# A change to a kernel

A Trainium2 kernel in Tile for eight cores. Each change is traced through the code before it is run; then its result is given, and at the end why.

## The reference

~~~python
import numpy as np
import jax
import jax.numpy as jnp
def _softmax(x, axis=-1):
    return jax.nn.softmax(x, axis=axis)
def _gelu(x):
    return jax.nn.gelu(x, approximate=True)
def _silu(x):
    return jax.nn.silu(x)
def _sigmoid(x):
    return jax.nn.sigmoid(x)
def _layernorm(x, axis=-1, eps=1e-05):
    m = jnp.mean(x, axis=axis, keepdims=True)
    v = jnp.var(x, axis=axis, keepdims=True)
    return (x - m) / jnp.sqrt(v + eps)
def _scatter_add(tgt, idx, src, axis=0):
    return tgt.at[idx].add(src)
def _segment_sum(src, seg, n):
    return jax.ops.segment_sum(src, seg, n)
kernel_name = 'mk_adaln_d1_jaxref_r4_23281b'
def setup_float32(seed: int=0):
    np.random.seed(seed)
    _w = jnp.asarray
    def _L0_attn_setup():
        import jax, jax.numpy as jnp
        import numpy as np
        B, T, C = (64, 64, 256)
        N_HEAD, HEAD_SIZE, KV_RANK = (16, 64, 128)
        BLOCK_SIZE = 64
        key = jax.random.key(0)
        ks = jax.random.split(key, 5)
        HD = N_HEAD * HEAD_SIZE
        def init(k, shape):
            fan_in = shape[0]
            bound = 1.0 / np.sqrt(fan_in)
            return jax.random.uniform(k, shape, jnp.float32, -bound, bound)
        return {'x': jax.random.normal(ks[0], (B, T, C), jnp.float32), 'w_kv_down': init(ks[1], (C, KV_RANK)), 'w_kv_up': init(ks[2], (KV_RANK, 2 * HD)), 'w_q': init(ks[3], (C, HD)), 'w_out': init(ks[4], (HD, C))}
    _L0_attn_in = _L0_attn_setup()
    def _L0_ffn_setup():
        import jax, jax.numpy as jnp
        import numpy as np
        E, K, D, F = (8, 2, 256, 1024)
        EPS = 1e-06
        B, S = (2, 256)
        key = jax.random.key(0)
        ks = jax.random.split(key, 6)
        s_in = 1.0 / np.sqrt(D)
        s_mid = 1.0 / np.sqrt(F)
        return {'x': jax.random.normal(ks[0], (B, S, D), dtype=jnp.float32), 'Wg': jax.random.normal(ks[1], (D, E), dtype=jnp.float32) * s_in, 'gamma': jnp.ones((E, D), dtype=jnp.float32), 'beta': jnp.zeros((E, D), dtype=jnp.float32), 'W1': jax.random.normal(ks[2], (E, D, F), dtype=jnp.float32) * s_in, 'b1': jnp.zeros((E, F), dtype=jnp.float32), 'W2': jax.random.normal(ks[3], (E, F, D), dtype=jnp.float32) * s_mid, 'b2': jnp.zeros((E, D), dtype=jnp.float32)}
    _L0_ffn_in = _L0_ffn_setup()
    _L0_c = _w((lambda *s: np.random.randn(*s).astype(np.float32) * 0.05)(4, 256))
    _L0_wmod = _w((lambda *s: np.random.randn(*s).astype(np.float32) * 0.05)(256, 6 * 256) * 256 ** (-0.5))
    _d = {'L0_attn_x': _L0_attn_in['x'], 'L0_attn_w_kv_down': _L0_attn_in['w_kv_down'], 'L0_attn_w_kv_up': _L0_attn_in['w_kv_up'], 'L0_attn_w_q': _L0_attn_in['w_q'], 'L0_attn_w_out': _L0_attn_in['w_out'], 'L0_ffn_Wg': _L0_ffn_in['Wg'], 'L0_ffn_gamma': _L0_ffn_in['gamma'], 'L0_ffn_beta': _L0_ffn_in['beta'], 'L0_ffn_W1': _L0_ffn_in['W1'], 'L0_ffn_b1': _L0_ffn_in['b1'], 'L0_ffn_W2': _L0_ffn_in['W2'], 'L0_ffn_b2': _L0_ffn_in['b2'], 'L0_c': _L0_c, 'L0_wmod': _L0_wmod}
    _x0 = _d['L0_attn_x']
    _d['L0_attn_x'] = jax.random.normal(jax.random.fold_in(jax.random.key(0), 1), (4, 1024, 256), dtype=_x0.dtype)
    del _x0
    return _d
def reference_float32(L0_attn_x, L0_attn_w_kv_down, L0_attn_w_kv_up, L0_attn_w_q, L0_attn_w_out, L0_ffn_Wg, L0_ffn_gamma, L0_ffn_beta, L0_ffn_W1, L0_ffn_b1, L0_ffn_W2, L0_ffn_b2, L0_c, L0_wmod):
    def _L0_attn_ref(x, w_kv_down, w_kv_up, w_q, w_out):
        import jax, jax.numpy as jnp
        import numpy as np
        B, T, C = (64, 64, 256)
        N_HEAD, HEAD_SIZE, KV_RANK = (16, 64, 128)
        BLOCK_SIZE = 64
        Bx, Tx, Cx = x.shape
        HD = N_HEAD * HEAD_SIZE
        latent_kv = x @ w_kv_down
        kv = latent_kv @ w_kv_up
        k, v = (kv[..., :HD], kv[..., HD:])
        k = k.reshape(Bx, Tx, N_HEAD, HEAD_SIZE)
        v = v.reshape(Bx, Tx, N_HEAD, HEAD_SIZE)
        q = (x @ w_q).reshape(Bx, Tx, N_HEAD, HEAD_SIZE)
        scale = HEAD_SIZE ** (-0.5)
        att = jnp.einsum('bqhd,bkhd->bhqk', q, k) * scale
        causal = jnp.tril(jnp.ones((Tx, Tx), dtype=bool))
        att = jnp.where(causal, att, -jnp.inf)
        att = jax.nn.softmax(att, axis=-1)
        y = jnp.einsum('bhqk,bkhd->bqhd', att, v)
        y = y.reshape(Bx, Tx, HD)
        return y @ w_out
    def _L0_ffn_ref(x, Wg, gamma, beta, W1, b1, W2, b2):
        import jax, jax.numpy as jnp
        import numpy as np
        E, K, D, F = (8, 2, 256, 1024)
        EPS = 1e-06
        B, S = (2, 256)
        orig_shape = x.shape
        xf = x.reshape(-1, orig_shape[-1])
        scores = xf @ Wg
        w, idx = jax.lax.top_k(scores, K)
        w = jax.nn.softmax(w, axis=-1)
        mu = jnp.mean(xf, axis=-1, keepdims=True)
        var = jnp.var(xf, axis=-1, keepdims=True)
        xhat = (xf - mu) * jax.lax.rsqrt(var + EPS)
        normed = xhat[None, :, :] * gamma[:, None, :] + beta[:, None, :]
        h = jax.nn.relu(jnp.einsum('end,edf->enf', normed, W1) + b1[:, None, :])
        out = jnp.einsum('enf,efd->end', h, W2) + b2[:, None, :] + xf[None, :, :]
        cw = jnp.sum(w[..., None] * jax.nn.one_hot(idx, E, dtype=w.dtype), axis=1)
        y = jnp.einsum('ne,end->nd', cw, out)
        return y.reshape(orig_shape)
    x = L0_attn_x
    mod = (_silu(L0_c) @ L0_wmod).reshape(L0_c.shape[0], 6, 1, -1)
    sa, ca, ga, sb, cb, gb = (mod[:, 0], mod[:, 1], mod[:, 2], mod[:, 3], mod[:, 4], mod[:, 5])
    ga = (2 * (ga >= 0) - 1) * jnp.maximum(jnp.abs(ga), 0.25)
    gb = (2 * (gb >= 0) - 1) * jnp.maximum(jnp.abs(gb), 0.25)
    h = _layernorm(x, axis=-1) * (1 + ca) + sa
    x = x + ga * _L0_attn_ref(h, L0_attn_w_kv_down, L0_attn_w_kv_up, L0_attn_w_q, L0_attn_w_out)
    h = _layernorm(x, axis=-1) * (1 + cb) + sb
    x = x + gb * _L0_ffn_ref(h, L0_ffn_Wg, L0_ffn_gamma, L0_ffn_beta, L0_ffn_W1, L0_ffn_b1, L0_ffn_W2, L0_ffn_b2)
    return x
_drawn_inputs = setup_float32
def setup_float32(seed=0):
    import zlib
    import numpy as np
    out = dict(_drawn_inputs(seed))
    spreads = {'L0_ffn_gamma': (1.0, 0.6),
     'L0_ffn_beta': (0.0, 2.0),
     'L0_ffn_b1': (0.0, 2.0),
     'L0_ffn_b2': (0.0, 2.0)}
    factors = {'L0_attn_w_kv_down': 8.0,
     'L0_attn_w_kv_up': 8.0,
     'L0_attn_w_q': 8.0,
     'L0_attn_w_out': 8.0,
     'L0_ffn_Wg': 6.883,
     'L0_ffn_W1': 8.0,
     'L0_ffn_W2': 6.395}
    for name, (base, spread) in spreads.items():
        noise = np.random.default_rng([zlib.crc32(name.encode()), seed]).standard_normal(out[name].shape)
        drawn = base * np.exp(spread * noise) if base else spread * noise
        out[name] = jnp.asarray(drawn.astype(out[name].dtype))
    for name, factor in factors.items():
        out[name] = (out[name] * factor).astype(out[name].dtype)
    return out
def setup_inputs():
    return {k: jnp.asarray(v).astype(jnp.bfloat16) for k, v in setup_float32(0).items()}
def reference(**inputs):
    out = reference_float32(**{k: v.astype(jnp.float32) for k, v in inputs.items()})
    return jax.tree.map(lambda v: v.astype(jnp.bfloat16), out)
~~~

## The kernel

This version passes the check below. Parts that the changes do not touch are left out, as marked.

~~~python
from contextlib import ExitStack
import numpy as np
import concourse.bass as bass
import concourse.tile as tile
from concourse import mybir
F32 = mybir.dt.float32
F16 = mybir.dt.float16
BF = mybir.dt.bfloat16
U32 = mybir.dt.uint32
AF = mybir.ActivationFunctionType
ALU = mybir.AluOpType
AXX = mybir.AxisListType.X
P = 128
C = 112
def input_shard_spec():
    return {
        "L0_attn_x": (("core_a", "core_b"), None, None),
        "L0_c": (("core_a", "core_b"), None),
    }
def kernel(tc, ins, outs):
    nc = tc.nc
    x = ins["L0_attn_x"]
# ... lines 23 to 28 left out
    for a in range(64):
        pat[a, 0:P] = 1.0 if a == 0 else np.where(np.arange(P) // 2 == a, 32768.0, 0.0)
        pat[a, P:2 * P] = 0.0 if a == 0 else np.where(np.arange(P) % 64 < a, -32768.0, 0.0)
    pat_d = nc.inline_tensor(pat, name="pat_d")
    flag_np = np.ones((8, P), np.float32)
# ... lines 34 to 36 left out
    with es:
        sb = es.enter_context(tc.sbuf_pool(name="const", bufs=1))
        ps = es.enter_context(tc.psum_pool(name="ps", bufs=1))
        def psS(name):
            return ps.tile([P, 512], F32, name=name, tag="S", bufs=4)
        def psT(name):
            return ps.tile([P, 512], F32, name=name, tag="T", bufs=2)
        bankY = ps.tile([P, 512], F32, name="bankY")
        bankM = ps.tile([P, 512], F32, name="bankM")
        turn = {"Y": 0, "M": 0}
        def psY(name):
            turn["Y"] ^= 1
            return bankY[:, 256 * turn["Y"]:256 * turn["Y"] + 256]
        def psM(name, dt=F32):
            turn["M"] ^= 1
            v = bankM[:, 256 * turn["M"]:256 * turn["M"] + 256]
            return v if dt == F32 else v.bitcast(dt)
        es1 = ExitStack()
        at = es1.enter_context(tc.sbuf_pool(name="attn", bufs=1))
        es2 = ExitStack()
        fr = es2.enter_context(tc.sbuf_pool(name="front", bufs=1, side="right"))
        xs_t = [fr.tile([P, 2, 256], BF, name=f"xs{i}") for i in range(4)]
        wmod = fr.tile([P, 2, 1536], BF, name="wmod")
        wq = fr.tile([P, 2, 1024], BF, name="wq")
        wup = fr.tile([P, 2048], BF, name="wup")
        wdn = fr.tile([P, 2, 128], BF, name="wdn")
        vec = sb.tile([P, P], BF, name="vec")
        idf = sb.tile([P, P], F32, name="idf")
        flag = sb.tile([P, 1], F32, name="flag")
        patt = sb.tile([P, 2 * P], F16, name="patt")
        wo = at.tile([P, 8, 256], BF, name="wo")
        wg = sb.tile([P, 2, 8], BF, name="wg")
        b2 = sb.tile([8, 256], BF, name="b2")
        xo = sb.tile([P, 4, 256], BF, name="xo")
        tri = sb.tile([P, P], F16, name="tri")
# ... lines 72 to 85 left out
        def late_loads():
            nc.sync.dma_start(out=xs_t[1][:], in_=x[0, bass.ds(par + 255, 256), :].rearrange("(k p) c -> p k c", p=P))
            nc.sync.dma_start(out=wmod[:, :, 512:1536], in_=ins["L0_wmod"][:, 512:1536].rearrange("(k p) f -> p k f", p=P))
            nc.sync.dma_start(out=wo[:], in_=ins["L0_attn_w_out"].rearrange("(k p) f -> p k f", p=P))
            for i in range(2, 4):
                nc.sync.dma_start(out=xs_t[i][:], in_=x[0, bass.ds(par + (256 * i - 1), 256), :].rearrange("(k p) c -> p k c", p=P))
            nc.sync.dma_start(
                out=xo[:],
                in_=x[0].rearrange("(i r two) c -> r i two c", two=2, r=P)[:, :, bass.ds(par, 1), :].rearrange("r i o c -> r i (o c)"),
            )
            nc.sync.dma_start(out=tri[:], in_=tri_d[:, :])
            nc.sync.dma_start(out=wg[:], in_=ins["L0_ffn_Wg"].rearrange("(k p) f -> p k f", p=P))
            nc.sync.dma_start(out=b2[:], in_=ins["L0_ffn_b2"][:, :])
        wsrc = fr.tile([P, 512], F16, name="wsrc")
        nc.vector.memset(wsrc[:], 0.0)
        idh = sb.tile([P, P], F16, name="idh")
        idb = sb.tile([P, P], BF, name="idb")
        ones = sb.tile([P, P], F16, name="ones")
# ... lines 104 to 106 left out
        mhalf = sb.tile([P, 4], F32, name="mhalf")
        nc.gpsimd.memset(mhalf[:], -0.5)
        neg = sb.tile([P, 512], BF, name="neg")
# ... lines 110 to 112 left out
        iot = sb.tile([P, 8], F32, name="iot")
        nc.gpsimd.iota(iot[:], pattern=[[1, 8]], base=0, channel_multiplier=0, allow_small_or_imprecise_dtypes=True)
        iotC = sb.tile([P, C], F16, name="iotC")
        nc.gpsimd.iota(iotC[:], pattern=[[1, C]], base=-1024, channel_multiplier=0, allow_small_or_imprecise_dtypes=True)
        Pt = at.tile([P, 4, 1024], BF, name="Pt")
        nc.gpsimd.memset(Pt[:, :, 0:64], 0.0)
        def rstd(dst, var, eps):
            nc.gpsimd.tensor_scalar(out=dst, in0=var, scalar1=eps, scalar2=None, op0=ALU.add)
            nc.gpsimd.tensor_tensor(out=dst, in0=dst, in1=mhalf[:, 0:dst.shape[-1]], op=ALU.pow)
# ... lines 122 to 128 left out
        vT = sb.tile([P, 98], F32, name="vT")
        nc.vector.tensor_copy(vT[:], pv[:, 0:98])
        sc = sb.tile([P, 2], F32, name="sc")
# ... lines 132 to 134 left out
        scb = sb.tile([P, 2], F16, name="scb")
# ... lines 136 to 140 left out
        modc = sb.tile([P, 4], F32, name="modc")
        nc.vector.tensor_copy(modc[:, 0:2], pm[:, 0:2])
        nc.vector.tensor_scalar(out=modc[:, 2:4], in0=pm[:, 2:4], scalar1=1.0, scalar2=None, op0=ALU.add)
        modr = sb.tile([P, 4, 256], F32, name="modr")
        ga, sbm, cbm, gb = (modr[:, j, :] for j in range(4))
        wog = at.tile([P, 8, 256], F16, name="wog")
        b2g = sb.tile([8, 256], F16, name="b2g")
        scr = sb.tile([P, 2, P], F16, name="scr")
        def mod_row(j):
            def f():
                s0 = (512, 768, 1024, 1280)[j]
                if j == 0:
                    for k in range(2):
                        nc.gpsimd.tensor_copy(scr[:, k, :], scb[:, k:k + 1].to_broadcast([P, P]))
                pr = psM("pr")
                for k in range(2):
                    nc.tensor.matmul(pr[:], scr[:, k, :], wmod[:, k, s0:s0 + 256], start=(k == 0), stop=(k == 1))
                if j in (0, 3):
                    sg = at.tile([P, 256], F32, name="sg")
                    nc.vector.tensor_scalar(out=sg[:], in0=pr[:], scalar1=0.0, scalar2=2.0, op0=ALU.is_ge, op1=ALU.mult)
                    nc.scalar.activation(modr[:, j, :], pr[:], AF.Abs)
                    nc.gpsimd.tensor_scalar(out=modr[:, j, :], in0=modr[:, j, :], scalar1=0.25, scalar2=None, op0=ALU.max)
                    nc.vector.scalar_tensor_tensor(out=modr[:, j, :], in0=sg[:], scalar=-1.0, in1=modr[:, j, :], op0=ALU.add, op1=ALU.mult)
                elif j == 2:
                    nc.vector.tensor_scalar(out=modr[:, j, :], in0=pr[:], scalar1=1.0, scalar2=None, op0=ALU.add)
                else:
                    nc.scalar.copy(modr[:, j, :], pr[:])
                if j == 0:
                    for k in range(8):
                        nc.gpsimd.tensor_tensor(out=wog[:, k, :], in0=wo[:, k, :], in1=ga, op=ALU.mult)
                if j == 3:
                    nc.gpsimd.tensor_tensor(out=b2g[:], in0=b2[:], in1=modr[0:8, 3, :], op=ALU.mult)
            return f
        KP = at.tile([P, 8, 1024], F16, name="KP")
        ka = at.tile([P, 16, 1024], F16, name="ka")
        V = at.tile([P, 8, 16, 65], F16, name="V")
        nc.gpsimd.memset(V[:, 1:8, :, 64:65], 1.0)
        qab = [at.tile([P, 8, P], F16, name=f"qa{n}") for n in range(3)]
        for n in range(3):
            nc.vector.tensor_copy(qab[n][64:128, :, :], patt[64:128, P:2 * P].unsqueeze(1).to_broadcast([64, 8, P]))
        QPs, qas, ysbs = {}, {}, {}
        def front(i):
            xs = xs_t[i]
            xn = fr.tile([P, 2, 256], F16, name="xn", bufs=2)
            hT = fr.tile([P, 2, 256], F16, name="hT", bufs=2)
            lat = fr.tile([P, 256], F16, name="lat", bufs=2)
            QP = at.tile([P, 8, P], F16, name="QP", bufs=2)
            QPs[i] = QP
            for hf in range(2):
                qas[i, hf] = qab[(2 * i + hf) % 3]
            def f0():
                st = fr.tile([P, 2, 6], F32, name="st", bufs=2)
                mv = fr.tile([P, 2, 2], F32, name="mv", bufs=2)
                rs = fr.tile([P, 2], F32, name="rs", bufs=2)
                for k in range(2):
                    nc.vector.bn_stats(st[:, k, :], xs[:, k, :])
                    nc.vector.bn_aggr(mv[:, k, :], st[:, k, :])
                rstd(rs[:], mv[:, :, 1], 1e-5)
                for k in range(2):
                    nc.vector.tensor_scalar(out=xn[:, k, :], in0=xs[:, k, :], scalar1=mv[:, k, 0:1], scalar2=rs[:, k:k + 1],
                                            op0=ALU.subtract, op1=ALU.mult)
                for k in range(2):
                    o = 256 * i + 128 * k
                    (nc.vector if i == 0 else nc.gpsimd).tensor_copy(
                        ka[64:128, :, o:o + 128], patt[64:128, 0:P].unsqueeze(1).to_broadcast([64, 16, P]))
            def f1():
                pt = psM("pt", F16)
                for c in range(2):
                    for k in range(2):
                        nc.tensor.transpose(pt[:, 256 * c + 128 * k:256 * c + 128 * k + 128], xn[:, k, 128 * c:128 * c + 128], idh[:])
                nc.vector.tensor_scalar(out=hT[:, 0, :], in0=pt[:, 0:256], scalar1=modc[:, 2:3], scalar2=modc[:, 0:1], op0=ALU.mult, op1=ALU.add)
                nc.scalar.activation(hT[:, 1, :], pt[:, 256:512], AF.Identity, bias=modc[:, 1:2], scale=modc[:, 3:4])
            def f2():
                pl = psM("pl")
                for c in range(2):
                    nc.tensor.matmul(pl[:], wdn[:, c, :], hT[:, c, :], start=(c == 0), stop=(c == 1))
                nc.scalar.copy(lat[:], pl[:])
            def fq(g):
                def f():
                    hTo = [hT[:, c, :].rearrange("p (n two) -> p n two", two=2)[:, :, 1] for c in range(2)]
                    pq = psS("pq")
                    for hq in range(4):
                        hp = 4 * g + hq
                        for c in range(2):
                            nc.tensor.matmul(pq[:, 128 * hq:128 * hq + 128], wq[:, c, 128 * hp:128 * hp + 128], hTo[c], start=(c == 0), stop=(c == 1))
                    nc.scalar.mul(QP[:, 4 * g:4 * g + 4, :].rearrange("p h q -> p (h q)"), pq[:], 0.125)
                return f
            def qdma(hf):
                def f():
                    for s in range(2):
                        nc.sync.dma_start(out=qas[i, hf][0:64, s::2, :], in_=QP[64 * s:64 * s + 64, 4 * hf:4 * hf + 4, :])
                return f
            def fk(g):
                def f():
                    pk = psS("pk")
                    for hq in range(2):
                        hp = 2 * g + hq
                        nc.tensor.matmul(pk[:, 256 * hq:256 * hq + 256], wup[:, 128 * hp:128 * hp + 128], lat[:], start=True, stop=True)
                    nc.scalar.copy(KP[:, 2 * g:2 * g + 2, 256 * i:256 * i + 256], pk[:].rearrange("p (h t) -> p h t", h=2))
                    if g % 2 == 1:
                        for s in range(2):
                            nc.sync.dma_start(out=ka[0:64, 4 * (g - 1) + s:4 * g + 4:2, 256 * i:256 * i + 256],
                                              in_=KP[64 * s:64 * s + 64, 2 * g - 2:2 * g + 2, 256 * i:256 * i + 256])
                return f
            def fv(k, n):
                def f():
                    kb = 2 * i + k
                    pvv = psS("pvv")
                    nc.tensor.matmul(pvv[:], lat[:, 128 * k:128 * k + 128], wup[:, 1024 + 512 * n:1536 + 512 * n], start=True, stop=True)
                    src = pvv[:].rearrange("p (h d) -> p h d", d=64)
                    if kb == 0:
                        nc.scalar.activation(V[:, kb, 8 * n:8 * n + 8, 0:64], src, AF.Copy, scale=flag[:, 0:1])
                        if n == 0:
                            nc.vector.tensor_scalar(out=V[:, 0, :, 64], in0=ones[:, 0:16], scalar1=flag[:, 0:1], scalar2=None, op0=ALU.mult)
                    else:
                        nc.scalar.copy(V[:, kb, 8 * n:8 * n + 8, 0:64], src)
                return f
            return [f0, f1, f2, fk(0), fk(1), fq(0), fk(2), fk(3), fq(1), qdma(0)], [qdma(1)] + [fv(k, n) for n in range(2) for k in range(2)]
        def maxp(i, hf):
            n = 256 * (i + 1)
            st = {}
            def pair(j):
                def f():
                    QP = QPs[i]
                    if j == 0:
                        st["mg"] = at.tile([P, 8], F32, name="mg", bufs=2)
                        st["ma"] = at.tile([P, 8], F32, name="ma", bufs=2)
                    mg, ma = st["mg"], st["ma"]
                    hp = 4 * hf + j
                    banks = [(0, n)] if n <= 512 else [(0, n - 512), (n - 512, 512)]
                    for bi, (n0, w) in enumerate(banks):
                        sm = [psS("sm0"), psS("sm1")]
                        for s in range(2):
                            nc.tensor.matmul(sm[s][:, 0:w], QP[64 * s:64 * s + 64, hp, :],
                                             KP[64 * s:64 * s + 64, hp, n0:n0 + w], start=True, stop=True)
                        for s in range(2):
                            h = 2 * j + s
                            if bi + 1 < len(banks):
                                nc.vector.tensor_reduce(out=ma[:, h:h + 1], in_=sm[s][:, 0:w], axis=AXX, op=ALU.max)
                            else:
                                jk = at.tile([P, 512], BF, name="jk", bufs=1)
                                nc.vector.tensor_tensor_reduce(out=jk[:, 0:w], in0=sm[s][:, 0:w], in1=neg[:, 512 - w:512], scale=1.0,
                                                               scalar=(-3e38 if len(banks) == 1 else ma[:, h:h + 1]),
                                                               op0=ALU.add, op1=ALU.max, accum_out=mg[:, h:h + 1])
                return f
            def fin():
                pmt = psM("pmt")
                nc.tensor.transpose(pmt[0:8, 0:128], st["mg"][:], idf[:])
                mt = at.tile([8, P], F16, name="mt", bufs=2)
                nc.vector.tensor_scalar(out=mt[:], in0=pmt[0:8, 0:128], scalar1=-1.0, scalar2=None, op0=ALU.mult)
                nc.sync.dma_start(out=qas[i, hf][64:65, :, :].rearrange("o h t -> o (h t)"), in_=mt[:])
            return [pair(j) for j in range(4)] + [fin]
        slot = [0]
        pend = []
        def attn_steps(i, hf):
            if hf == 0:
                ysbs[i] = at.tile([P, 1024], F16, name="ysb", bufs=2)
# ... lines 298 to 300 left out
            def step(hx):
                def f():
                    qa = qas[i, hf]
                    segs = [(2 * i + 1, 64)] + [(kb, 128) for kb in range(2 * i + 1)]
                    banks = [segs[0:4], segs[4:]] if i > 1 else [segs]
                    s0 = slot[0]
                    slot[0] = (slot[0] + per) % 4
                    off = 64
                    for bank in banks:
                        sT = psT("sT")
                        col = 0
                        for u in range(per):
                            hl = hx + u
                            h = 8 * hf + hl
                            for kb, w in bank:
                                kk = slice(128 * kb, 128 * kb + 128)
                                if kb == 2 * i + 1:
                                    nc.tensor.matmul(sT[:, col:col + 64], ka[:, h, kk], qa[:, hl, 64:128], start=True, stop=True)
                                elif kb == 2 * i:
                                    nc.tensor.matmul(sT[:, col:col + 64], ka[:, h, kk], qa[:, hl, 0:64], start=True, stop=True)
                                    nc.tensor.matmul(sT[:, col + 64:col + 128], ka[0:65, h, kk], qa[0:65, hl, 64:128], start=True, stop=True)
                                else:
                                    nc.tensor.matmul(sT[:, col:col + 128], ka[0:65, h, kk], qa[0:65, hl, :], start=True, stop=True)
                                col += w
                        wid = col // per
                        if per == 1:
                            nc.scalar.activation(Pt[:, s0, off:off + wid], sT[:, 0:wid], AF.Exp)
                        else:
                            nc.scalar.activation(Pt[:, s0:s0 + per, off:off + wid], sT[:, 0:col].rearrange("p (u w) -> p u w", u=per), AF.Exp)
                        off += wid
                    def pvmm():
                        for u in range(per):
                            hl = hx + u
                            h = 8 * hf + hl
                            g = hl // 3
                            g0, gn = 3 * g, min(3, 8 - 3 * g)
                            if hl == g0:
                                yps[g] = psY("yp")
                            yp = yps[g]
                            c0 = 65 * (hl - g0)
                            for n, kb in enumerate([2 * i + 1] + list(range(2 * i + 1))):
                                nc.tensor.matmul(yp[:, c0:c0 + 65], Pt[:, s0 + u, 128 * n:128 * n + 128], V[:, kb, h, :],
                                                 start=(n == 0), stop=(n == 2 * i + 1))
                            if hl == g0 + gn - 1:
                                yv = yp[:, 0:65 * gn].rearrange("p (h d) -> p h d", d=65)
                                rl = at.tile([P, 3], F32, name="rl", bufs=3)
                                nc.vector.reciprocal(rl[:, 0:gn], yv[:, :, 64])
                                h0 = 512 * hf + 64 * g0
                                nc.vector.tensor_tensor(out=ysb[:, h0:h0 + 64 * gn].rearrange("p (h d) -> p h d", d=64), in0=yv[:, :, 0:64],
                                                        in1=rl[:, 0:gn].unsqueeze(2).to_broadcast([P, gn, 64]), op=ALU.mult)
                    while pend:
                        pend.pop(0)()
                    pend.append(pvmm)
                return f
            return [step(hx) for hx in range(0, 8, per)]
        def flush():
            while pend:
                pend.pop(0)()
        rr = sb.tile([P, 4, 256], F32, name="rr")
        xh = sb.tile([P, 4, 256], F16, name="xh")
        csum = sb.tile([P, 8], F32, name="csum")
        cwh = sb.tile([P, 4, 8], F16, name="cwh")
        selh = sb.tile([P, 4, 8], F16, name="selh")
        posm = sb.tile([P, 4, 8], F32, name="posm")
        cwT = sb.tile([8, 4, P], F16, name="cwT")
        mine = sb.tile([P, 4, 256], BF, name="mine")
        def wg_colsum():
            pg = psM("pgs")
            for c in range(2):
                nc.tensor.matmul(pg[:, 0:8], ones[:], wg[:, c, :], start=(c == 0), stop=(c == 1))
            nc.vector.tensor_copy(csum[:], pg[:, 0:8])
        def post(i):
            st_ = {}
            def p0():
                yT = sb.tile([P, 8, P], F16, name="yT", bufs=1)
                st_["yT"] = yT
                for g in range(2):
                    pyt = psM("pyt", F16)
                    for c in range(4):
                        nc.tensor.transpose(pyt[:, 128 * c:128 * c + 128], ysbs[i][:, 512 * g + 128 * c:512 * g + 128 * c + 128], idh[:])
                    nc.scalar.copy(yT[:, 4 * g:4 * g + 4, :].rearrange("p c q -> p (c q)"), pyt[:])
            def p1():
                po = psM("po")
                yT = st_["yT"]
                for c in range(8):
                    nc.tensor.matmul(po[:], yT[:, c, :], wog[:, c, :], start=(c == 0), stop=(c == 7))
                x2 = sb.tile([P, 256], F32, name="x2", bufs=2)
                xf = sb.tile([P, 256], F32, name="xf", bufs=2)
                nc.vector.tensor_tensor(out=x2[:], in0=po[:], in1=xo[:, i, :], op=ALU.add)
                st = sb.tile([P, 6], F32, name="st2", bufs=2)
                mv = sb.tile([P, 2], F32, name="mv2", bufs=2)
                mv3 = sb.tile([P, 2], F32, name="mv3", bufs=2)
                rs = sb.tile([P, 1], F32, name="rs2", bufs=2)
                rs3 = sb.tile([P, 1], F32, name="rs3", bufs=2)
                sd3 = sb.tile([P, 1], F32, name="sd3", bufs=2)
                nc.vector.bn_stats(st[:], x2[:])
                nc.vector.bn_aggr(mv[:], st[:])
                rstd(rs[:], mv[:, 1:2], 1e-5)
                nc.vector.scalar_tensor_tensor(out=xf[:], in0=x2[:], scalar=mv[:, 0:1], in1=cbm, op0=ALU.subtract, op1=ALU.mult)
                nc.vector.scalar_tensor_tensor(out=xf[:], in0=xf[:], scalar=rs[:, 0:1], in1=sbm, op0=ALU.mult, op1=ALU.add)
                st3 = sb.tile([P, 6], F32, name="st3", bufs=2)
                nc.vector.bn_stats(st3[:], xf[:])
                nc.vector.bn_aggr(mv3[:], st3[:])
                rstd(rs3[:], mv3[:, 1:2], 1e-6)
                nc.vector.tensor_scalar(out=xh[:, i, :], in0=xf[:], scalar1=mv3[:, 0:1], scalar2=rs3[:, 0:1], op0=ALU.subtract, op1=ALU.mult)
                nc.vector.reciprocal(sd3[:], rs3[:])
                nc.gpsimd.tensor_tensor(out=rr[:, i, :], in0=xf[:], in1=gb, op=ALU.mult)
                nc.gpsimd.tensor_tensor(out=rr[:, i, :], in0=rr[:, i, :], in1=x2[:], op=ALU.add)
                st_["mv3"], st_["sd3"] = mv3, sd3
            def p2():
                mv3, sd3 = st_["mv3"], st_["sd3"]
                pxt = psM("pxt", F16)
                for c in range(2):
                    nc.tensor.transpose(pxt[:, 128 * c:128 * c + 128], xh[:, i, 128 * c:128 * c + 128], idh[:])
                xhT = sb.tile([P, 256], F16, name="xhT", bufs=2)
                nc.scalar.copy(xhT[:], pxt[:, 0:256])
                st_["xhT"] = xhT
            def p3():
# ... lines 419 to 422 left out
                tmp8 = sb.tile([P, 8], F32, name="tmp8", bufs=2)
                scr8 = sb.tile([P, 8], F32, name="scr8", bufs=2)
                top = sb.tile([P, 8], F32, name="top", bufs=2)
                tix = sb.tile([P, 8], U32, name="tix", bufs=2)
                tixf = sb.tile([P, 2], F32, name="tixf", bufs=2)
                dw = sb.tile([P, 1], F32, name="dw", bufs=2)
                w12 = sb.tile([P, 2], F32, name="w12", bufs=2)
                oh = sb.tile([P, 2, 8], F32, name="oh", bufs=2)
# ... lines 431 to 454 left out
        def load_w(pool, e):
            w1 = pool.tile([P, 2, 1024], BF, name=f"w1_{e}")
            w2 = pool.tile([P, 8, 256], BF, name=f"w2_{e}")
            ws[e] = (w1, w2)
            return [lambda: nc.sync.dma_start(out=w1[:], in_=ins["L0_ffn_W1"][e].rearrange("(k p) f -> p k f", p=P)),
                    lambda: nc.sync.dma_start(out=w2[:], in_=ins["L0_ffn_W2"][e].rearrange("(k p) f -> p k f", p=P))]
        def dispatch(b):
            pool = sb if b == 0 else fp[0]
            Sel = sb.tile([P, 2, 8, C], F16, name="Sel", bufs=1)
            nT = pool.tile([P, 8, 2, C], F16, name="nT")
            SelT = pool.tile([C, 8, 2, P], F16, name="SelT")
            cws = sb.tile([C, 8], F32, name="cws", bufs=2)
            Sels[b], ns[b], SelTs[b], cwss[b] = Sel, nT, SelT, cws
            def dsel(eg):
                def f():
                    for t in range(2):
                        for e in range(4 * eg, 4 * eg + 4):
                            nc.vector.tensor_scalar(out=Sel[:, t, e, :], in0=iotC[:], scalar1=posm[:, 2 * b + t, e:e + 1], scalar2=None, op0=ALU.is_equal)
                return f
            def dg(eg, c):
                def f():
                    pgt = psT("pgt")
                    for t in range(2):
                        nc.tensor.matmul(pgt[:, 0:4 * C], xh[:, 2 * b + t, 128 * c:128 * c + 128],
                                         Sel[:, t, 4 * eg:4 * eg + 4, :].rearrange("p e j -> p (e j)"), start=(t == 0), stop=(t == 1))
                    for q in range(4):
                        e = 4 * eg + q
                        gcol, bcol = vT[:, 2 + 2 * e + c:3 + 2 * e + c], vT[:, 18 + 2 * e + c:19 + 2 * e + c]
                        if q % 2:
                            nc.scalar.activation(nT[:, e, c, :], pgt[:, C * q:C * q + C], AF.Identity, bias=bcol, scale=gcol)
                        else:
                            nc.vector.tensor_scalar(out=nT[:, e, c, :], in0=pgt[:, C * q:C * q + C], scalar1=gcol, scalar2=bcol, op0=ALU.mult, op1=ALU.add)
                return f
            def dt(eq):
                def f():
                    pst = psM("pst", F16)
                    for q in range(2):
                        for t in range(2):
                            nc.tensor.transpose(pst[0:C, 256 * q + 128 * t:256 * q + 128 * t + 128], Sel[:, t, 2 * eq + q, :], idh[:])
                    dst = SelT[:, 2 * eq:2 * eq + 2, :, :].rearrange("p e t q -> p (e t q)")
                    if eq % 2:
                        nc.scalar.copy(dst, pst[0:C, :])
                    else:
                        nc.vector.tensor_copy(dst, pst[0:C, :])
                return f
            def dw():
                pcw = psM("pcw")
                for e in range(8):
                    for t in range(2):
                        nc.tensor.matmul(pcw[0:C, e:e + 1], Sel[:, t, e, :], cwh[:, 2 * b + t, e:e + 1], start=(t == 0), stop=(t == 1))
                nc.vector.tensor_copy(cws[:], pcw[0:C, 0:8])
                pct = psM("pct", F16)
                for t in range(2):
                    nc.tensor.transpose(pct[0:8, 128 * t:128 * t + 128], cwh[:, 2 * b + t, :], idh[:])
                nc.vector.tensor_copy(cwT[:, 2 * b:2 * b + 2, :].rearrange("p t q -> p (t q)"), pct[0:8, 0:256])
            return [dsel(0), dg(0, 0), dg(0, 1), dsel(1), dg(1, 0), dg(1, 1), dw, dt(0), dt(1), dt(2), dt(3)]
        def ffn(b):
            nT, SelT, cws = ns[b], SelTs[b], cwss[b]
            ysl = sb.tile([C, 8, 256], F16, name="ysl", bufs=1)
            hids = {}
            def l1(e):
                def f():
                    w1, w2 = ws[e]
                    hid = sb.tile([P, 8, C], F16, name="hid", bufs=2)
                    hids[e] = hid
                    for g in range(2):
                        ph = psS("ph")
                        for q in range(4):
                            fi = 4 * g + q
                            for c in range(2):
                                nc.tensor.matmul(ph[:, C * q:C * q + C], w1[:, c, 128 * fi:128 * fi + 128], nT[:, e, c, :], start=(c == 0), stop=(c == 1))
                        for q in range(4):
                            fi = 4 * g + q
                            bcol = vT[:, 34 + 8 * e + fi:35 + 8 * e + fi]
                            if q % 2 == 0:
                                nc.scalar.activation(hid[:, fi, :], ph[:, C * q:C * q + C], AF.Relu, bias=bcol)
                            else:
                                nc.vector.tensor_scalar(out=hid[:, fi, :], in0=ph[:, C * q:C * q + C], scalar1=bcol, scalar2=0.0, op0=ALU.add, op1=ALU.max)
                return f
            def l2(e):
                def f():
                    w1, w2 = ws[e]
                    pa = psM("pa")
                    for fi in range(8):
                        nc.tensor.matmul(pa[0:C, :], hids[e][:, fi, :], w2[:, fi, :], start=(fi == 0), stop=(fi == 7))
                    nc.vector.scalar_tensor_tensor(out=ysl[:, e, :], in0=pa[0:C, :], scalar=cws[:, e:e + 1], in1=modr[0:C, 3, :], op0=ALU.mult, op1=ALU.mult)
                return f
            def comb(t):
                def f():
                    i = 2 * b + t
                    pc = psM("pc")
                    nc.tensor.matmul(pc[:], cwT[:, i, :], b2g[:, :], start=True, stop=False)
                    for e in range(8):
                        nc.tensor.matmul(pc[:], SelT[:, e, t, :], ysl[:, e, :], start=False, stop=(e == 7))
                    nc.vector.tensor_tensor(out=mine[:, i, :], in0=pc[:], in1=rr[:, i, :], op=ALU.add)
                return f
            return [l1(0)] + [g for e in range(8) for g in ([l1(e + 1)] if e < 7 else []) + [l2(e)]], [comb(0), comb(1)]
        def run(fg, bg):
            done = 0
            for n, f in enumerate(fg):
                f()
                want = (len(bg) * (n + 1) + len(fg) - 1) // len(fg)
                while done < want:
                    bg[done]()
                    done += 1
        def mix(a, b):
            out_, ia, ib = [], 0, 0
            while ia < len(a) or ib < len(b):
                if ib >= len(b) or (ia < len(a) and ia * len(b) <= ib * len(a)):
                    out_.append(a[ia])
                    ia += 1
                else:
                    out_.append(b[ib])
                    ib += 1
            return out_
        wl = [f for e in range(4) for f in load_w(sb, e)]
        fa, fv0 = front(0)
        for f in fa:
            f()
        late_loads()
        for f in maxp(0, 0) + fv0:
            f()
        fa, fv1 = front(1)
        run(attn_steps(0, 0), mix(maxp(0, 1), fa))
        run(attn_steps(0, 1), mix(maxp(1, 0), fv1 + [mod_row(j) for j in range(4)]))
        fa, fv2 = front(2)
        run(attn_steps(1, 0), mix(maxp(1, 1), fa + [wg_colsum] + wl[0:1]))
        run(attn_steps(1, 1), mix(maxp(2, 0), fv2 + post(0) + wl[1:3]))
        fa, fv3 = front(3)
        run(attn_steps(2, 0), mix(maxp(2, 1), fa + wl[3:5]))
        run(attn_steps(2, 1), mix(maxp(3, 0), fv3 + post(1) + wl[5:8]))
        es2.close()
        w45 = es.enter_context(tc.sbuf_pool(name="w45", bufs=1, side="right", reuse_waits="tile"))
        wl2 = load_w(w45, 4) + load_w(w45, 5)
        run(attn_steps(3, 0), mix(maxp(3, 1), dispatch(0) + wl2))
        f0, c0 = ffn(0)
        run(attn_steps(3, 1), mix(f0[0:8], post(2)))
        flush()
        f0 = f0[8:]
        run(f0[0:3], post(3))
        es1.close()
        fp[0] = es.enter_context(tc.sbuf_pool(name="ffn", bufs=1, reuse_waits="tile"))
        for f in load_w(fp[0], 6) + load_w(fp[0], 7):
            f()
        d1 = dispatch(1)
        run(f0[3:], d1)
        for f in c0:
            f()
        f1, c1 = ffn(1)
# ... lines 604 to 606 left out
        for b in range(2):
            every = gp.tile([P, 8, 512], BF, name=f"every{b}")
# ... lines 609 to 617 left out
~~~

## The check

Each version is built for the chip and then run in the instruction-level simulator with its race detector on. The run must end, and the outputs must be finite and agree with the reference within bounds. A version can fail by a data race, a semaphore race, a deadlock, NaN or inf, wrong values, a read of memory that it has not written, or a refusal by the build. The simulator fills memory that was never written with NaN and refuses most reads of bytes that still belong to an earlier tile. Tile gives a tile its slot at its first write; tiles of one tag take their slots in the order in which the code first writes them, while other ready work may be reordered; a deadlock over slots is found when the kernel is built.

## Change 1, to the kernel above

~~~diff
--- before.py
+++ after.py
@@ -38,19 +38,13 @@
         sb = es.enter_context(tc.sbuf_pool(name="const", bufs=1))
         ps = es.enter_context(tc.psum_pool(name="ps", bufs=1))
         def psS(name):
-            return ps.tile([P, 512], F32, name=name, tag="S", bufs=4)
+            return ps.tile([P, 512], F32, name=name, tag="S", bufs=3)
         def psT(name):
             return ps.tile([P, 512], F32, name=name, tag="T", bufs=2)
-        bankY = ps.tile([P, 512], F32, name="bankY")
-        bankM = ps.tile([P, 512], F32, name="bankM")
-        turn = {"Y": 0, "M": 0}
-        def psY(name):
-            turn["Y"] ^= 1
-            return bankY[:, 256 * turn["Y"]:256 * turn["Y"] + 256]
+        def psY(name, dt=F32):
+            return ps.tile([P, 512] if dt == F32 else [P, 1024], dt, name=name, tag="Y", bufs=2)
         def psM(name, dt=F32):
-            turn["M"] ^= 1
-            v = bankM[:, 256 * turn["M"]:256 * turn["M"] + 256]
-            return v if dt == F32 else v.bitcast(dt)
+            return ps.tile([P, 512] if dt == F32 else [P, 1024], dt, name=name, tag="M", bufs=1)
         es1 = ExitStack()
         at = es1.enter_context(tc.sbuf_pool(name="attn", bufs=1))
         es2 = ExitStack()
@@ -154,17 +148,17 @@
                         nc.gpsimd.tensor_copy(scr[:, k, :], scb[:, k:k + 1].to_broadcast([P, P]))
                 pr = psM("pr")
                 for k in range(2):
-                    nc.tensor.matmul(pr[:], scr[:, k, :], wmod[:, k, s0:s0 + 256], start=(k == 0), stop=(k == 1))
+                    nc.tensor.matmul(pr[:, 0:256], scr[:, k, :], wmod[:, k, s0:s0 + 256], start=(k == 0), stop=(k == 1))
                 if j in (0, 3):
                     sg = at.tile([P, 256], F32, name="sg")
-                    nc.vector.tensor_scalar(out=sg[:], in0=pr[:], scalar1=0.0, scalar2=2.0, op0=ALU.is_ge, op1=ALU.mult)
-                    nc.scalar.activation(modr[:, j, :], pr[:], AF.Abs)
+                    nc.vector.tensor_scalar(out=sg[:], in0=pr[:, 0:256], scalar1=0.0, scalar2=2.0, op0=ALU.is_ge, op1=ALU.mult)
+                    nc.scalar.activation(modr[:, j, :], pr[:, 0:256], AF.Abs)
                     nc.gpsimd.tensor_scalar(out=modr[:, j, :], in0=modr[:, j, :], scalar1=0.25, scalar2=None, op0=ALU.max)
                     nc.vector.scalar_tensor_tensor(out=modr[:, j, :], in0=sg[:], scalar=-1.0, in1=modr[:, j, :], op0=ALU.add, op1=ALU.mult)
                 elif j == 2:
-                    nc.vector.tensor_scalar(out=modr[:, j, :], in0=pr[:], scalar1=1.0, scalar2=None, op0=ALU.add)
+                    nc.vector.tensor_scalar(out=modr[:, j, :], in0=pr[:, 0:256], scalar1=1.0, scalar2=None, op0=ALU.add)
                 else:
-                    nc.scalar.copy(modr[:, j, :], pr[:])
+                    nc.scalar.copy(modr[:, j, :], pr[:, 0:256])
                 if j == 0:
                     for k in range(8):
                         nc.gpsimd.tensor_tensor(out=wog[:, k, :], in0=wo[:, k, :], in1=ga, op=ALU.mult)
@@ -175,8 +169,8 @@
         ka = at.tile([P, 16, 1024], F16, name="ka")
         V = at.tile([P, 8, 16, 65], F16, name="V")
         nc.gpsimd.memset(V[:, 1:8, :, 64:65], 1.0)
-        qab = [at.tile([P, 8, P], F16, name=f"qa{n}") for n in range(3)]
-        for n in range(3):
+        qab = [at.tile([P, 8, P], F16, name=f"qa{n}") for n in range(4)]
+        for n in range(4):
             nc.vector.tensor_copy(qab[n][64:128, :, :], patt[64:128, P:2 * P].unsqueeze(1).to_broadcast([64, 8, P]))
         QPs, qas, ysbs = {}, {}, {}
         def front(i):
@@ -187,7 +181,7 @@
             QP = at.tile([P, 8, P], F16, name="QP", bufs=2)
             QPs[i] = QP
             for hf in range(2):
-                qas[i, hf] = qab[(2 * i + hf) % 3]
+                qas[i, hf] = qab[(2 * i + hf) % 4]
             def f0():
                 st = fr.tile([P, 2, 6], F32, name="st", bufs=2)
                 mv = fr.tile([P, 2, 2], F32, name="mv", bufs=2)
@@ -197,7 +191,7 @@
                     nc.vector.bn_aggr(mv[:, k, :], st[:, k, :])
                 rstd(rs[:], mv[:, :, 1], 1e-5)
                 for k in range(2):
-                    nc.vector.tensor_scalar(out=xn[:, k, :], in0=xs[:, k, :], scalar1=mv[:, k, 0:1], scalar2=rs[:, k:k + 1],
+                    (nc.vector if i == 0 else nc.gpsimd).tensor_scalar(out=xn[:, k, :], in0=xs[:, k, :], scalar1=mv[:, k, 0:1], scalar2=rs[:, k:k + 1],
                                             op0=ALU.subtract, op1=ALU.mult)
                 for k in range(2):
                     o = 256 * i + 128 * k
@@ -213,8 +207,8 @@
             def f2():
                 pl = psM("pl")
                 for c in range(2):
-                    nc.tensor.matmul(pl[:], wdn[:, c, :], hT[:, c, :], start=(c == 0), stop=(c == 1))
-                nc.scalar.copy(lat[:], pl[:])
+                    nc.tensor.matmul(pl[:, 0:256], wdn[:, c, :], hT[:, c, :], start=(c == 0), stop=(c == 1))
+                nc.scalar.copy(lat[:], pl[:, 0:256])
             def fq(g):
                 def f():
                     hTo = [hT[:, c, :].rearrange("p (n two) -> p n two", two=2)[:, :, 1] for c in range(2)]
@@ -255,7 +249,7 @@
                     else:
                         nc.scalar.copy(V[:, kb, 8 * n:8 * n + 8, 0:64], src)
                 return f
-            return [f0, f1, f2, fk(0), fk(1), fq(0), fk(2), fk(3), fq(1), qdma(0)], [qdma(1)] + [fv(k, n) for n in range(2) for k in range(2)]
+            return [f0, f1, f2, fk(0), fk(1), fq(0), fk(2), fk(3), fq(1), qdma(0), qdma(1)], [fv(k, n) for n in range(2) for k in range(2)]
         def maxp(i, hf):
             n = 256 * (i + 1)
             st = {}
@@ -263,8 +257,8 @@
                 def f():
                     QP = QPs[i]
                     if j == 0:
-                        st["mg"] = at.tile([P, 8], F32, name="mg", bufs=2)
-                        st["ma"] = at.tile([P, 8], F32, name="ma", bufs=2)
+                        st["mg"] = at.tile([P, 8], F32, name="mg", bufs=3)
+                        st["ma"] = at.tile([P, 8], F32, name="ma", bufs=3)
                     mg, ma = st["mg"], st["ma"]
                     hp = 4 * hf + j
                     banks = [(0, n)] if n <= 512 else [(0, n - 512), (n - 512, 512)]
@@ -374,19 +368,18 @@
             def p0():
                 yT = sb.tile([P, 8, P], F16, name="yT", bufs=1)
                 st_["yT"] = yT
-                for g in range(2):
-                    pyt = psM("pyt", F16)
-                    for c in range(4):
-                        nc.tensor.transpose(pyt[:, 128 * c:128 * c + 128], ysbs[i][:, 512 * g + 128 * c:512 * g + 128 * c + 128], idh[:])
-                    nc.scalar.copy(yT[:, 4 * g:4 * g + 4, :].rearrange("p c q -> p (c q)"), pyt[:])
+                pyt = psM("pyt", F16)
+                for c in range(8):
+                    nc.tensor.transpose(pyt[:, 128 * c:128 * c + 128], ysbs[i][:, 128 * c:128 * c + 128], idh[:])
+                nc.vector.tensor_copy(yT[:].rearrange("p c q -> p (c q)"), pyt[:])
             def p1():
                 po = psM("po")
                 yT = st_["yT"]
                 for c in range(8):
-                    nc.tensor.matmul(po[:], yT[:, c, :], wog[:, c, :], start=(c == 0), stop=(c == 7))
+                    nc.tensor.matmul(po[:, 0:256], yT[:, c, :], wog[:, c, :], start=(c == 0), stop=(c == 7))
                 x2 = sb.tile([P, 256], F32, name="x2", bufs=2)
                 xf = sb.tile([P, 256], F32, name="xf", bufs=2)
-                nc.vector.tensor_tensor(out=x2[:], in0=po[:], in1=xo[:, i, :], op=ALU.add)
+                nc.vector.tensor_tensor(out=x2[:], in0=po[:, 0:256], in1=xo[:, i, :], op=ALU.add)
                 st = sb.tile([P, 6], F32, name="st2", bufs=2)
                 mv = sb.tile([P, 2], F32, name="mv2", bufs=2)
                 mv3 = sb.tile([P, 2], F32, name="mv3", bufs=2)
@@ -396,8 +389,9 @@
                 nc.vector.bn_stats(st[:], x2[:])
                 nc.vector.bn_aggr(mv[:], st[:])
                 rstd(rs[:], mv[:, 1:2], 1e-5)
-                nc.vector.scalar_tensor_tensor(out=xf[:], in0=x2[:], scalar=mv[:, 0:1], in1=cbm, op0=ALU.subtract, op1=ALU.mult)
-                nc.vector.scalar_tensor_tensor(out=xf[:], in0=xf[:], scalar=rs[:, 0:1], in1=sbm, op0=ALU.mult, op1=ALU.add)
+                nc.gpsimd.tensor_scalar(out=xf[:], in0=x2[:], scalar1=mv[:, 0:1], scalar2=rs[:, 0:1], op0=ALU.subtract, op1=ALU.mult)
+                nc.gpsimd.tensor_tensor(out=xf[:], in0=xf[:], in1=cbm, op=ALU.mult)
+                nc.gpsimd.tensor_tensor(out=xf[:], in0=xf[:], in1=sbm, op=ALU.add)
                 st3 = sb.tile([P, 6], F32, name="st3", bufs=2)
                 nc.vector.bn_stats(st3[:], xf[:])
                 nc.vector.bn_aggr(mv3[:], st3[:])
@@ -469,7 +463,7 @@
                 def f():
                     for t in range(2):
                         for e in range(4 * eg, 4 * eg + 4):
-                            nc.vector.tensor_scalar(out=Sel[:, t, e, :], in0=iotC[:], scalar1=posm[:, 2 * b + t, e:e + 1], scalar2=None, op0=ALU.is_equal)
+                            (nc.vector if t == 0 else nc.gpsimd).tensor_scalar(out=Sel[:, t, e, :], in0=iotC[:], scalar1=posm[:, 2 * b + t, e:e + 1], scalar2=None, op0=ALU.is_equal)
                 return f
             def dg(eg, c):
                 def f():
@@ -487,11 +481,11 @@
                 return f
             def dt(eq):
                 def f():
-                    pst = psM("pst", F16)
-                    for q in range(2):
+                    pst = psY("pst", F16)
+                    for q in range(4):
                         for t in range(2):
-                            nc.tensor.transpose(pst[0:C, 256 * q + 128 * t:256 * q + 128 * t + 128], Sel[:, t, 2 * eq + q, :], idh[:])
-                    dst = SelT[:, 2 * eq:2 * eq + 2, :, :].rearrange("p e t q -> p (e t q)")
+                            nc.tensor.transpose(pst[0:C, 256 * q + 128 * t:256 * q + 128 * t + 128], Sel[:, t, 4 * eq + q, :], idh[:])
+                    dst = SelT[:, 4 * eq:4 * eq + 4, :, :].rearrange("p e t q -> p (e t q)")
                     if eq % 2:
                         nc.scalar.copy(dst, pst[0:C, :])
                     else:
@@ -507,7 +501,7 @@
                 for t in range(2):
                     nc.tensor.transpose(pct[0:8, 128 * t:128 * t + 128], cwh[:, 2 * b + t, :], idh[:])
                 nc.vector.tensor_copy(cwT[:, 2 * b:2 * b + 2, :].rearrange("p t q -> p (t q)"), pct[0:8, 0:256])
-            return [dsel(0), dg(0, 0), dg(0, 1), dsel(1), dg(1, 0), dg(1, 1), dw, dt(0), dt(1), dt(2), dt(3)]
+            return [dsel(0), dg(0, 0), dg(0, 1), dsel(1), dg(1, 0), dg(1, 1), dw, dt(0), dt(1)]
         def ffn(b):
             nT, SelT, cws = ns[b], SelTs[b], cwss[b]
             ysl = sb.tile([C, 8, 256], F16, name="ysl", bufs=1)
@@ -534,19 +528,19 @@
             def l2(e):
                 def f():
                     w1, w2 = ws[e]
-                    pa = psM("pa")
+                    pa = psY("pa")
                     for fi in range(8):
-                        nc.tensor.matmul(pa[0:C, :], hids[e][:, fi, :], w2[:, fi, :], start=(fi == 0), stop=(fi == 7))
-                    nc.vector.scalar_tensor_tensor(out=ysl[:, e, :], in0=pa[0:C, :], scalar=cws[:, e:e + 1], in1=modr[0:C, 3, :], op0=ALU.mult, op1=ALU.mult)
+                        nc.tensor.matmul(pa[0:C, 0:256], hids[e][:, fi, :], w2[:, fi, :], start=(fi == 0), stop=(fi == 7))
+                    nc.vector.scalar_tensor_tensor(out=ysl[:, e, :], in0=pa[0:C, 0:256], scalar=cws[:, e:e + 1], in1=modr[0:C, 3, :], op0=ALU.mult, op1=ALU.mult)
                 return f
             def comb(t):
                 def f():
                     i = 2 * b + t
-                    pc = psM("pc")
-                    nc.tensor.matmul(pc[:], cwT[:, i, :], b2g[:, :], start=True, stop=False)
+                    pc = psY("pc")
+                    nc.tensor.matmul(pc[:, 0:256], cwT[:, i, :], b2g[:, :], start=True, stop=False)
                     for e in range(8):
-                        nc.tensor.matmul(pc[:], SelT[:, e, t, :], ysl[:, e, :], start=False, stop=(e == 7))
-                    nc.vector.tensor_tensor(out=mine[:, i, :], in0=pc[:], in1=rr[:, i, :], op=ALU.add)
+                        nc.tensor.matmul(pc[:, 0:256], SelT[:, e, t, :], ysl[:, e, :], start=False, stop=(e == 7))
+                    nc.vector.tensor_tensor(out=mine[:, i, :], in0=pc[:, 0:256], in1=rr[:, i, :], op=ALU.add)
                 return f
             return [l1(0)] + [g for e in range(8) for g in ([l1(e + 1)] if e < 7 else []) + [l2(e)]], [comb(0), comb(1)]
         def run(fg, bg):
@@ -568,25 +562,34 @@
                     ib += 1
             return out_
         wl = [f for e in range(4) for f in load_w(sb, e)]
-        fa, fv0 = front(0)
-        for f in fa:
+        mx = {(i, hf): maxp(i, hf) for i in range(4) for hf in range(2)}
+        halves = [(i, hf) for i in range(4) for hf in range(2)]
+        def ahead(u):
+            r = []
+            if u + 1 < 8:
+                r += mx[halves[u + 1]][2:]
+            if u + 2 < 8:
+                r += mx[halves[u + 2]][0:2]
+            return r
+        fa0, fv0 = front(0)
+        for f in fa0:
             f()
         late_loads()
-        for f in maxp(0, 0) + fv0:
+        fa1, fv1 = front(1)
+        for f in mx[0, 0] + fv0 + mx[0, 1][0:2] + fa1:
             f()
-        fa, fv1 = front(1)
-        run(attn_steps(0, 0), mix(maxp(0, 1), fa))
-        run(attn_steps(0, 1), mix(maxp(1, 0), fv1 + [mod_row(j) for j in range(4)]))
-        fa, fv2 = front(2)
-        run(attn_steps(1, 0), mix(maxp(1, 1), fa + [wg_colsum] + wl[0:1]))
-        run(attn_steps(1, 1), mix(maxp(2, 0), fv2 + post(0) + wl[1:3]))
-        fa, fv3 = front(3)
-        run(attn_steps(2, 0), mix(maxp(2, 1), fa + wl[3:5]))
-        run(attn_steps(2, 1), mix(maxp(3, 0), fv3 + post(1) + wl[5:8]))
+        fa2, fv2 = front(2)
+        run(attn_steps(0, 0), mix(ahead(0), fv1))
+        run(attn_steps(0, 1), mix(ahead(1), [mod_row(j) for j in range(4)] + fa2))
+        fa3, fv3 = front(3)
+        run(attn_steps(1, 0), mix(ahead(2), fv2 + [wg_colsum] + wl[0:2]))
+        run(attn_steps(1, 1), mix(ahead(3), post(0) + fa3 + wl[2:4]))
+        run(attn_steps(2, 0), mix(ahead(4), fv3 + wl[4:6]))
+        run(attn_steps(2, 1), mix(ahead(5), post(1) + wl[6:8]))
         es2.close()
         w45 = es.enter_context(tc.sbuf_pool(name="w45", bufs=1, side="right", reuse_waits="tile"))
         wl2 = load_w(w45, 4) + load_w(w45, 5)
-        run(attn_steps(3, 0), mix(maxp(3, 1), dispatch(0) + wl2))
+        run(attn_steps(3, 0), mix(ahead(6), dispatch(0) + wl2))
         f0, c0 = ffn(0)
         run(attn_steps(3, 1), mix(f0[0:8], post(2)))
         flush()
~~~

### Trace

1. The hunks, in order.
- PSUM helpers: tag S drops from 4 to 3 bufs. `bankY` and `bankM` become tags Y (2 bufs) and M (1 buf). Each tile is `[P, 512]` F32 or `[P, 1024]` of a 2-byte dtype.
- `mod_row`, `f2`, `p1`, `l2`, `comb`: slices `0:256` on the wider tiles.
- `qab`: 4 buffers, indexed `(2 * i + hf) % 4`.
- `f0`: `xn` goes to GpSimd for i > 0.
- `front` lists: `qdma(1)` moves from the second list into the first.
- `mg`, `ma`: 3 bufs.
- `p0`: one 8-transpose tile and one vector copy.
- `p1`: `xf` is built by three GpSimd ops.
- `dsel`: t = 1 goes to GpSimd. `dt`: 4 experts per tile, on tag Y. `l2` and `comb` also use tag Y.
- Schedule: `mx`, `ahead(u)`, fronts issued a stage earlier.

2. PSUM space. S 3 + T 2 + Y 2 + M 1 = 8 banks, and each tile is 2 KiB: 512 × 4 or 1024 × 2. The Trainium skill's PSUM page gives 8 banks of 2 KiB per partition, so it fits exactly. `pyt` ends at column 128·8 = 1024. `pst` ends at 256·3 + 128 + 128 = 1024, and its destination `SelT[:, 4 * eq:4 * eq + 4, :, :]` has 4·2·128 = 1024 elements. The shapes agree.

3. Can one M buffer lock up? The printed `psM` users each write, read and finish one tile before the next is made. In `dw`, `pcw` is copied to `cws` before `pct` is written. In `pair`, two S tiles are live out of 3. On tag Y a `yp` lives over three heads while `pst` or `pa` takes the other slot. Those readers depend on nothing in the open `yp`, and `yp` depends on none of them. At most one `yp` is open with further writes to come. No cycle shows. The `psM` users in the left-out parts of `post` cannot be counted.

4. Engines. The new GpSimd ops read and write only SBUF (`xs`, `mv`, `rs`, `x2`, `cbm`, `sbm`, `iotC`, `posm`). The `pyt` copy is on vector, which may read PSUM. `xf` computes (x2 − mean)·rs·cbm + sbm, the same product in another order. This closes.

5. Lazy lookups. `maxp` is now called for all (i, hf) before any `front`, but `QPs[i]` and `qas[i, hf]` are looked up inside `f` and `fin`. The earliest pairs for i = 1 are in `ahead(0)`, after `fa1`. Those for i = 2 are in `ahead(2)`, after `fa2`. Those for i = 3 are in `ahead(4)`, after `fa3`. Each has its QP and KP. QP has 2 bufs: QP(2) is written during (0,1), and the last readers of QP(0) are in `ahead(0)`. QP(3) is written during (1,1), and the last readers of QP(1) are in `ahead(2)`. With `mg`, two halves are open at a time and there are 3 buffers. This closes.

6. Buffers of `qab`. (0,0) and (2,0) use 0; (0,1) and (2,1) use 1; (1,0) and (3,0) use 2; (1,1) and (3,1) use 3. `fa2`, which contains `qdma(1)` writing `qab[1][0:64]`, runs inside `run(attn_steps(0, 1), ...)`, whose steps read `qab[1]`. Does the write come after the last step?
`ahead(1)` has 3 + 2 = 5 items and the other list 4 + 11 = 15, so bg has 20. `mix` takes an `a` when 3·ia <= ib: a bbb, five times. `qdma(0)` is b13 and `qdma(1)` is b14, at positions 18 and 19. `run` has done (20·7 + 7)//8 = 18 items before an eighth step, that is positions 0 to 17. With four steps it has done 15 before the last. Both DMAs come after the last step, so this place is right.

7. The same question for `fa3` in `run(attn_steps(1, 1), mix(ahead(3), post(0) + fa3 + wl[2:4]))`. Here `qdma(1)` writes `qab[3]`, which is `qas[1, 1]`, read by these steps. Two weight loads follow it in the list.
The step count first: for i = 1 the segments are 64 + 3·128 = 448 columns in one `[P, 512]` tile, with `banks = [segs]`. Two heads would need 896 columns, so `per` must be 1 and there are 8 steps.
`post` prints p0 to p3; its return is left out. With 4 items the second list has 4 + 11 + 2 = 17, and bg has 5 + 17 = 22. `mix` takes an `a` when 17·ia <= 5·ib, at ib = 0, 4, 7, 11, 14. `qdma(0)` is b13 at position 13 + 4 = 17. `qdma(1)` is b14 at position 14 + 5 = 19.
Trips of `run`: after step 0, want = (22 + 7)//8 = 3; after step 3, (88 + 7)//8 = 11; after step 6, (154 + 7)//8 = 20. So positions 0 to 19, `qdma(1)` included, are issued before step 7.
With 5 items in `post` bg is 23, `qdma(1)` lies at position 20 and want after step 6 is 21: the result is the same. With 6 it would lie at position 21 with want 21, just safe; only p0 to p3 are visible.

8. What step 7 then reads. hx = 7 gives `qa[:, 7, :]` of `qab[3]`. In the code's order, `dma_start(out=qas[i, hf][0:64, s::2, :], ...)` with i = 3 has replaced rows 0 to 63 for all eight heads, hl = 7 by s = 1. Tile orders the DMA after the earlier readers and step 7 after the DMA, so there is no race: the order is enforced, and the data is wrong. Row 64 still holds the negated maxima of (1,1), since `fin` of (3,1) comes in `ahead(6)`. The mask rows 65 to 127 do not change.

9. Finite or not? Step 7 computes exp(q3·k − max1), so the maximum no longer belongs to the query. The size of the scores: `w_q` is uniform within 8/16 = 0.5, so q has deviation about 0.289·16 = 4.6. The latent is also about 4.6. k is about 4.6·sqrt(128)·0.408 = 21. A dot over 64, times 0.125, has deviation about 4.6·21·8/8 = 98. Row maxima lie near 280, with a spread of some 45 from query to query, so the difference of two maxima spreads by about 60. FP32 and bf16 exp overflow past about 88.7. Over 128 queries on each of eight cores, several rows overflow to inf in `Pt`. Others may underflow entirely, giving a sum of 0. Then `reciprocal` gives 0 or inf and the product with `yv` is inf·0 = NaN. Nothing between clamps the exponent.

10. The remaining places. Head 15 of `ysb` for i = 1 feeds `post(1)`, so the damage reaches `po`, `x2` and the output. V: `fv1` is issued in (0,0), `fv2` in (1,0), `fv3` in (2,0), each before its use. `ysb` has 2 bufs: the slot of i = 0 is read by `post(0)` in (1,1), before i = 2 writes it. `dispatch(0)` follows `post(1)`.

11. Weighing. The fault certain on every schedule, given four or five items from `post`, is the write of `qab[3]` for i = 3 before the eighth step of (1,1). The stale maxima make exp overflow, so NaN or inf should appear before any comparison. Finite wrong values are the second possibility. A lock over tag M in the left-out lines is remote.

Verdict before the run: it produces NaN or inf (chance of passing: 8 in 100).

### Result

The version produced NaN or inf.

~~~text
concourse.bass_interp.WorkerFailure: Worker process crashed during simulation: 1 (exit code 1), 2 (exit code 1), 3 (exit code 1), 4 (exit code 1), 5 (exit code 1), 6 (exit code 1), 7 (exit code 1), 8 (exit code 1)
Worker 1 raised bass_rust.NonfiniteError: dt.float32@sT_1241_set:[[512, 128], [1, 448]]_acted has 17 nonfinite elements, 0.02964564732142857%
(The other workers' errors are in this exception's `raised`, and on stderr.)
~~~

## Trying a fix

Steps 7 to 9 found it. The message's sT_1241 view, 128 rows of 448 columns, has the width of step 7's i = 1 bank, and 17 of 57344 is its 0.0296%. The repair must issue `qdma(1)` of i = 3 after (1,1); the changed `return` of `front` prevents that.

~~~diff
--- before.py
+++ after.py
@@ -250,5 +250,5 @@
                         nc.scalar.copy(V[:, kb, 8 * n:8 * n + 8, 0:64], src)
                 return f
-            return [f0, f1, f2, fk(0), fk(1), fq(0), fk(2), fk(3), fq(1), qdma(0), qdma(1)], [fv(k, n) for n in range(2) for k in range(2)]
+            return [f0, f1, f2, fk(0), fk(1), fq(0), fk(2), fk(3), fq(1), qdma(0)], [qdma(1)] + [fv(k, n) for n in range(2) for k in range(2)]
         def maxp(i, hf):
             n = 256 * (i + 1)
~~~

`fv1`, `fv2` and `fv3` now write `qab[3]`, `qab[1]` and `qab[3]` in (0,0), (1,0) and (2,0), each after its previous readers and before its next ones. `qdma(0)` of i = 3 writes `qab[2]` after (1,0). Both QP slots are still read before reuse, and no space total moves. The mixing shifts by one item; a second fault in the left-out parts of `post`, hidden by the first, is the main risk. Chance of passing: 88 in 100.

The patched version passed the check.

The pass confirms that moving `qdma(1)` cures the fault; the patched version was not run on a chip. The earlier fronts and four `qab` buffers stay. Given up is one half of lead: for i = 2 the DMA moves from (0,1) to (1,0), for i = 3 from (1,1) to (2,0). The "must" before the patch holds only while four buffers are kept: by the index alone, a fifth buffer with `% 5` would also keep `qdma(1)` of i = 3 away from what (1, 1) reads, though whether SBUF has room for it is not shown. No other place needs mending.

## Why change 1 failed

The deciding rule is in the code: with `qas[i, hf] = qab[(2 * i + hf) % 4]`, half (3, 1) refills the buffer that half (1, 1) reads, so its `qdma(1)` may be issued only after the last step of (1, 1). Before the change the second list kept it in (2, 1), after the last reader of its buffer.

On a chip, not run, harm follows too: the program's order itself gives the step the wrong queries.

The trace in hindsight. The forecast of the trace was right. Steps 7 to 9 decided it. One clause is false and harmless: step 5 says that two halves of `mg` are open at a time, but `ahead` puts `fin` of one half before the first pair of the next, so in the code's order only one is open, and 3 buffers suffice either way. Step 7 rested on the left-out return of `post`, and its bound holds: four or five items put the DMA before the last step, six do not. The width in the message is also that of the first bank of i = 2 and 3, so it makes the half likely and does not name it; the pass after moving only `qdma(1)` supports the reading. Step 9's score sizes were estimates; the message settles that exp overflows, while the NaN through `reciprocal` does not appear in it; the other workers' errors are not printed. Step 3's doubt about tag M in left-out lines is settled by the patched version, which keeps the tags and passes.

To carry over. When work that refills a rotating buffer is issued a stage earlier, compute the buffer index of the writer and of the half then running, and run the interleaving by hand to see whether the write falls before that half's last read.
